# A change to a kernel

A Trainium2 kernel in raw Bass. Each change is traced through the code before it is run; then its result is given, and at the end why.

## The inputs

From the reference program:

~~~python
kernel_name = 'mk_gps_d2_gnn_r16_cf0e25'
~~~

The reference program's inputs, by name, type and shape:

~~~text
x: float32 [3125, 256]
src: int32 [100000]
dst: int32 [100000]
edge_weight: float32 [100000]
L0_gnn_eps: float32 [1]
L0_gnn_W1: float32 [256, 512]
L0_gnn_b1: float32 [512]
L0_gnn_W2: float32 [512, 256]
L0_gnn_b2: float32 [256]
L0_gnn_gamma: float32 [256]
L0_gnn_beta: float32 [256]
L0_mix_t: float32 [4]
L0_mix_w_qkv: float32 [256, 384]
L0_mix_mem_kv: float32 [2, 4, 32, 4]
L0_mix_w_out: float32 [128, 256]
L0_mix_b_out: float32 [256]
L0_mix_g_out: float32 [256]
L0_mix_g_pre: float32 [256]
L0_ffn_Wg: float32 [8, 256]
L0_ffn_bg: float32 [8]
L0_ffn_W1: float32 [8, 1024, 256]
L0_ffn_b1: float32 [8, 1024]
L0_ffn_W2: float32 [8, 256, 1024]
L0_ffn_b2: float32 [8, 256]
L1_gnn_W1: float32 [256, 256]
L1_gnn_b1: float32 [256]
L1_gnn_W2: float32 [256, 256]
L1_gnn_b2: float32 [256]
L1_mix_w_qkv: float32 [1536, 256]
L1_mix_w_out: float32 [256, 512]
L1_mix_b_out: float32 [256]
L1_ffn_Wr: float32 [256, 8]
L1_ffn_W1s: float32 [256, 1024]
L1_ffn_b1s: float32 [1024]
L1_ffn_W2s: float32 [1024, 256]
L1_ffn_b2s: float32 [256]
L1_ffn_W1p: float32 [8, 256, 1024]
L1_ffn_b1p: float32 [8, 1024]
L1_ffn_W2p: float32 [8, 1024, 256]
L1_ffn_b2p: float32 [8, 256]
~~~

## The kernel

This version passes the check below. Parts that the changes do not touch are left out, as marked.

~~~python
from contextlib import ExitStack
import concourse.bass as bass
from concourse import mybir
F32 = mybir.dt.float32
I32 = mybir.dt.int32
BF16 = mybir.dt.bfloat16
F32R = mybir.dt.float32r
U32 = mybir.dt.uint32
ALU = mybir.AluOpType
ACT = mybir.ActivationFunctionType
AX = mybir.AxisListType.X
N = 3125
D = 256
T = 25
NP = T * 128
LAST = N - (T - 1) * 128
LANES = 16
STEPS = (3, 4, 7, 7, 4, 6, 6, 8, 4)
SETS = len(STEPS)
FIRST = tuple(sum(STEPS[:i]) for i in range(SETS + 1))
SP_ = FIRST[-1]
ET = LANES * SP_
EDGES = (0, 6, 12, 18, 22, 25)
BANDS = len(EDGES) - 1
BW = 768
PW = 640
BLK = NP * 128
ZEROED = (2, 4, 8, 11, 13, 16, 19, 23, 25)
READY = (2, 4, 6, 7, 8)
NSLOT = 32
TS = 256
HID = 1024
P1 = 2 * HID + 8
P2 = 8 * D + D
ENGINES = ("pe", "dve", "act", "pool", "sp")
def flat(waits):
    out = []
    for w in waits:
        if isinstance(w, list):
            out += flat(w)
        elif w is not None:
            out.append(w)
    return out
def width(band):
    return 128 * (EDGES[band + 1] - EDGES[band])
class Plan:
    def __init__(self, sem):
        self.sem = sem
        self.q = {e: [] for e in ENGINES}
        self.count = {}
        self.handles = {}
    def bump(self, name, by):
        if name not in self.handles:
            self.handles[name] = self.sem(name)
        self.count[name] = self.count.get(name, 0) + by
        return (name, self.count[name])
    def do(self, en, fn, *waits, inc=True):
        tok = self.bump("s_" + en, 1) if inc else None
        self.q[en].append((flat(waits), fn, "s_" + en if inc else None, 1))
        return tok
    def dma(self, en, slot, out, in_, *waits, **kw):
        tok = self.bump("d_" + slot, 16)
        self.q[en].append((flat(waits), lambda e: e.dma_start(out, in_, **kw), "d_" + slot, 16))
        return tok
    def raw_dma(self, en, slot, fn, *waits):
        tok = self.bump("d_" + slot, 16)
        self.q[en].append((flat(waits), fn, "d_" + slot, 16))
        return tok
    def code(self, en, fn, *waits):
        self.q[en].append((flat(waits), fn, None, 0))
    def emit(self, en, e):
        seen = {}
        for waits, fn, s, by in self.q[en]:
            need = {}
            for name, v in waits:
                need[name] = max(need.get(name, 0), v)
            for name, v in need.items():
                if seen.get(name, 0) < v:
                    e.wait_ge(self.handles[name], v)
                    seen[name] = v
            ins = fn(e)
            if s is not None:
                ins.then_inc(self.handles[s], by)
class Ring:
    def __init__(self, bufs):
        self.bufs = bufs
        self.free = [[] for _ in bufs]
        self.held = [False] * len(bufs)
        self.i = -1
    def take(self):
        n = len(self.bufs)
        self.i = next(i % n for i in range(self.i + 1, self.i + 1 + n) if not self.held[i % n])
        self.held[self.i] = True
        return self.i, self.bufs[self.i], self.free[self.i]
    def give(self, i, *toks):
        self.held[i] = False
        self.free[i] = list(toks)
    def after(self, *toks):
        for f in self.free:
            f += flat(toks)
    def last(self):
        return flat(self.free)
def gps_kernel(nc, a, out):
    ctx = ExitStack()
    with ctx:
        at = {}
        def sb(name, shape, dt=F32):
            at[name] = nc.sbuf_base
            return ctx.enter_context(nc.sbuf_tensor(name, shape, dt))
        def rounded(name, n, first=0):
            return nc.alloc_sbuf_tensor_at(f"{name}_r{first}", [128, n], F32R, offset=at[name] + 4 * first)
        def dram(name, shape):
            return nc.dram_tensor(name, shape, F32, kind="Internal").ap()
        P = Plan(lambda name: ctx.enter_context(nc.semaphore(name)))
        do, dma = P.do, P.dma
        A = dram("adj", (NP * NP + LANES * 128, 2))
        AW = dram("adjw", (NP, NP))
        XD = dram("xd", (NP + 128, D))
        Y = dram("y", (NP + 128, D))
        X = sb("X", [128, T, D])
        XN = sb("XN", [128, T, D])
        XT = sb("XT", [128, 2, NP])
        H = sb("H", [128, 2, NP])
        WB = sb("WB", [128, 2 * (P1 + P2)])
        ABUF = [WB[:, i * 2 * BW:(i + 1) * 2 * BW] for i in range(4)]
        CBUF = [WB[:, (8 + i) * BW:(9 + i) * BW] for i in range(3)]
        WBr, XNr = rounded("WB", 8 * PW), rounded("XN", T * D)
        SPLIT = [WBr[:, i * 2 * PW:(i + 1) * 2 * PW] for i in range(4)]
        RAW = [WB[:, (8 + i) * PW:(9 + i) * PW] for i in range(4)]
        DR = sb("DR", [128, NP])
        R1 = sb("R1", [128, 2, 8 * TS])
        SC = sb("SC", [128, 4, 512])
        CB = sb("CB", [128, 128 * 4 + 8 + 1 + 32 + 2 + LANES + 2 + 128 + T + 1])
# ... lines 134 to 140 left out
        none = CB[:, 685 + LANES + T:686 + LANES + T]
        ones = sb("ones", [128, 128])
        wa = sb("wa", [128, 2048])
        wb_ = sb("wb_", [128, 2048])
        w1 = wa[:, 0:1024].rearrange("p (c n) -> p c n", c=2)
        w2 = wa[:, 1024:2048].rearrange("p (c n) -> p c n", c=4)
        wkv = wa[:, :].rearrange("p (c n) -> p c n", c=2)
        gw = wb_[:, 0:768].rearrange("p (c n) -> p c n", c=2)
        wo0 = wb_[:, 768:1024]
        wq = wb_[:, 0:1024].rearrange("p (c n) -> p c n", c=4)
        wo1 = wb_[:, 1024:2048].rearrange("p (c n) -> p c n", c=4)
        wg = [sb(f"wg{i}", [128, 2, 8]) for i in range(2)]
        gc = [sb(f"gc{i}", [128, 2, D]) for i in range(2)]
        cols = sb("cols", [128, 20])
        b1c, b2c, gac, bec = cols[:, 0:4], cols[:, 4:6], cols[:, 6:8], cols[:, 8:10]
        gprec, gb1, gb2, epsc = cols[:, 10:12], cols[:, 12:14], cols[:, 14:16], cols[:, 16:17]
        rows = sb("rows", [128, 3 * D + 8])
        bout0, gout0, bout1 = rows[:, 0:D], rows[:, D:2 * D], rows[:, 2 * D:3 * D]
        bg = rows[:, 3 * D:3 * D + 8]
        small = sb("small", [128, 1000])
        bankt = [ctx.enter_context(nc.psum_tensor(f"bank{i}", [128, 512], F32)) for i in range(8)]
        B = Ring([b[:, :] for b in bankt])
# ... lines 163 to 166 left out
        srcf = edge[:, NP:NP + ET]
        srci = edge[:, NP + ET:NP + 2 * ET].bitcast(I32)
        dsti = edge[:, NP + 2 * ET:NP + 3 * ET].bitcast(I32)
        wc = DR[:, 0:5 * ET // 2].bitcast(BF16).rearrange("p (t c) -> p t c", c=5)
        rest = DR[:, 5 * ET // 2:7 * ET // 2]
        keyi = SC[:, 2:4, :].rearrange("p a n -> p (a n)")[:, 0:ET].bitcast(I32)
        spots = (5504 + 224, 2304 + 352, 5504, 2304 + 128, 2304, 6016 + 192, 6016, 2816 + 128, 2816)
        vals = [edge[:, o:o + 2 * LANES * STEPS[b]] for b, o in enumerate(spots)]
        flagi = sb("flagi", [1, 1], I32)
        t_edge = [dma("act", "e0", srci, a["src"]), dma("act", "e1", dsti, a["dst"]),
                  dma("act", "e2", ewf, a["ew"])]
# ... lines 178 to 184 left out
        def cload(name, dst, src):
            return dma("act", name, dst, src)
        t_g = [cload("w_w1", w1, a["g_w1"].rearrange("(c p) n -> p c n", p=128)),
               cload("w_w2", w2, a["g_w2"].rearrange("(c p) n -> p c n", p=128))]
        t_gw = cload("w_qkv", gw, a["m_wqkv"].rearrange("(c p) n -> p c n", p=128))
        t_wo0 = cload("w_wo0", wo0, a["m_wout"])
# ... lines 191 to 200 left out
        memk = small[:, 900:904]
        memkT = sb("memkT", [4, 128])
        memvT = sb("memvT", [4, 129])
        tmv = do("dve", lambda e: e.memset(memvT[:, 128:129], 1.0))
        t_mem = [cload("mk", memk, a["m_mk"]), cload("mkT", memkT[:, :], a["m_mkT"]),
# ... lines 206 to 210 left out
        def fill(view, src):
            zt.append(dma("sp", f"z{len(zt) % 8}", view, src, t_zero, t_diag, zt[-8] if len(zt) >= 8 else None))
# ... lines 213 to 238 left out
        def by_set(v, b, order):
            o = FIRST[b] * LANES
            return v[:, o:o + STEPS[b] * LANES].rearrange(order, l=LANES)
# ... lines 242 to 322 left out
        def scatter_all(e):
            lane = [P.handles[f"d_lane{l}"] for l in range(LANES)]
            band = P.handles["s_band"]
            apart = e.value_load(flagi[0:1, 0:1], min_val=0, max_val=1)
            def wait(toks):
                for name, v in flat([toks]):
                    e.wait_ge(P.handles[name], v)
            def steps(one_at_a_time):
                if one_at_a_time:
                    wait(t_band[-1])
                for b in range(SETS):
                    if not one_at_a_time:
                        wait(t_band[ZEROED[b] - 1])
                    for s in range(STEPS[b]):
                        n = FIRST[b] + s
                        wait(t_run.get((b, s)))
                        for l in range(LANES):
                            if s:
                                e.wait_ge(lane[l], 16 * n)
                            if one_at_a_time and (s or l):
                                e.wait_ge(lane[(l - 1) % LANES], 16 * (n + 1) if l else 16 * n)
                            c = n * LANES + l
                            e.indirect_dma_start(
# ... lines 346 to 364 left out
        rstd = small[:, 300:325]
        def rsqrt_of(dst, src, *waits, add=0.0, mul=1.0, low=None):
            if low is None:
                t = do("dve", lambda e: e.tensor_scalar(dst, src, mul, add, ALU.mult, ALU.add), *waits)
                t = do("act", lambda e: e.sqrt(dst, dst), t)
            else:
                t = do("act", lambda e: e.sqrt(dst, src), *waits)
                t = do("dve", lambda e: e.tensor_scalar(dst, dst, low, None, ALU.max), t)
            return do("dve", lambda e: e.reciprocal(dst, dst), t)
# ... lines 374 to 379 left out
            def scores(g, tt):
                for t in range(g, min(g + 4, T)):
                    for c in range(2):
                        score = do("pe", lambda e, t=t, c=c: e.matmul(
                            gb[:, t * 8:t * 8 + 8], XT[:, c, t * 128:(t + 1) * 128], wg[gate][:, c, :],
                            start=(c == 0), stop=(c == 1)), gfr, tt, t_wg, inc=(c == 1))
                return score
# ... lines 387 to 424 left out
        QK = [WB[:, t * qkw:(t + 1) * qkw] if t < 22 else qk_hi[:, (t - 22) * qkw:(t - 21) * qkw] for t in range(T)]
# ... lines 426 to 521 left out
        to, tsq = [], None
# ... lines 523 to 587 left out
            def parts_of(n):
                ri, rb, rfr = raw.take()
                band, st = divmod(n, T)
                tl = dma("sp", f"rw{ri}", rb, AW[st * 128:(st + 1) * 128, band * PW:(band + 1) * PW], rfr, t_aw)
                si, sbuf, sfr = split.take()
                ah, al = sbuf[:, 0:PW], sbuf[:, PW:2 * PW]
                th_ = do("act", lambda e: e.copy(ah, rb), tl, sfr)
                tl_ = do("dve", lambda e: e.tensor_tensor(al, rb, ah.bitcast(F32), ALU.subtract), th_)
                raw.give(ri, tl_)
                ahead.append((si, ah, al, [th_, tl_]))
# ... lines 598 to 623 left out
        def degree(st, band, av, tl):
            d = DR[:, 128 * EDGES[band]:128 * EDGES[band + 1]]
            if st == 0:
                dlast[band] = do("dve", lambda e: e.tensor_copy(d, av[:, :, 0]), tl, t_prep)
            else:
                dlast[band] = do("dve", lambda e: e.tensor_tensor(d, d, av[:, :, 0], ALU.add), tl, dlast[band])
            return dlast[band]
        dcol = small[:, 860:885]
        t_dc, t_m = [], {}
        def degrees(band):
            w = width(band) // 2
            for j in range(2):
# ... lines 636 to 638 left out
                t = do("pe", lambda e, bk=bk, d=d: e.matmul(bk[:, 0:w], ones[:, :], d, start=True, stop=True), fr, dlast[band])
                t1 = do("dve", lambda e, bk=bk, d=d: e.tensor_scalar(d, bk[:, 0:w], 1e-30, None, ALU.max), t)
                t2 = do("dve", lambda e, bk=bk, m=m: e.tensor_scalar(m, bk[:, 0:w], 0.0, None, ALU.is_gt), t, t_mix0, t_m.get(j))
                B.give(bi, t1, t2)
                t1 = do("act", lambda e, d=d: e.sqrt(d, d), t1)
# ... lines 644 to 652 left out
        def gin(c, n0, w, bk, tm):
            t = do("dve", lambda e: e.scalar_tensor_tensor(H[:, c, n0:n0 + w], XT[:, c, n0:n0 + w], epsc, bk[:, 0:w],
                                                           ALU.mult, ALU.add), tm, te1, t_prep, tt)
            gin_done.setdefault(n0, []).append(t)
            return t
# ... lines 658 to 660 left out
        def batch_stats(band):
            w = width(band) // 2
            for j in range(2):
                n0 = 128 * EDGES[band] + j * w
                for c in range(2):
                    t_bst[c].append(do("dve", lambda e, c=c, n0=n0, j=j: e.bn_stats(
                        bst[:, c, 2 * band + j, :], H[:, c, n0:min(N, n0 + w)]), t_lay[c, n0], t_mix0))
        hr = Ring([R1[:, i, 0:2 * BW].rearrange("p (h n) -> p h n", h=4) for i in range(2)])
        th2, t_lay, t_bst = [], {}, [[], []]
        def layers(band):
            w = width(band) // 2
            for n0 in (128 * EDGES[band], 128 * EDGES[band] + w):
                hi, hb, hfr = hr.take()
                tr = []
                for hc in range(4):
                    bi, bk, fr = B.take()
                    for c in range(2):
                        t = do("pe", lambda e, bk=bk, hc=hc, c=c, n0=n0: e.matmul(
                            bk[:, 0:w], w1[:, c, hc * 128:(hc + 1) * 128], H[:, c, n0:n0 + w],
                            start=(c == 0), stop=(c == 1)), fr, gin_done[n0], t_g, inc=(c == 1))
                    t = do("act", lambda e, bk=bk, hc=hc, hb=hb: e.activation(
                        hb[:, hc, 0:w], bk[:, 0:w], ACT.Relu, bias=b1c[:, hc:hc + 1]), t, hfr, t_cols, t_mix0, t_zread)
                    B.give(bi, t)
                    tr.append(t)
                for c in range(2):
                    bi, bk, fr = B.take()
                    for hc in range(4):
                        t = do("pe", lambda e, bk=bk, hc=hc, c=c, hb=hb: e.matmul(
                            bk[:, 0:w], w2[:, hc, c * 128:(c + 1) * 128], hb[:, hc, 0:w],
                            start=(hc == 0), stop=(hc == 3)), fr, tr, inc=(hc == 3))
                    t2 = do("act", lambda e, bk=bk, c=c, n0=n0: e.activation(
                        H[:, c, n0:n0 + w], bk[:, 0:w], ACT.Identity, bias=b2c[:, c:c + 1]), t)
# ... lines 693 to 710 left out
        for j in range(T):
# ... lines 712 to 715 left out
            tbn[j] = tb
        def add_turned(src, ready, waits, done):
            def tile(t):
                if t not in done:
                    t0, n = t // 2 * 2, min(2, T - t // 2 * 2)
                    bi, bk, fr = B.take()
                    for j in range(n):
                        for c in range(2):
                            tp = do("pe", lambda e, j=j, c=c: e.transpose(
                                bk[:, j * D + c * 128:j * D + (c + 1) * 128], src[:, c, (t0 + j) * 128:(t0 + j + 1) * 128], ident),
                                fr, ready if isinstance(ready, list) else [ready[t0 + n - 1], ready[t0]], inc=(j == n - 1 and c == 1))
                    tp = do("dve", lambda e: e.tensor_tensor(
                        X[:, t0:t0 + n, :], X[:, t0:t0 + n, :], bk[:, 0:n * D].rearrange("p (t d) -> p t d", d=D), ALU.add), tp, waits)
                    B.give(bi, tp)
                    for j in range(n):
                        done[t0 + j] = tp
                return done[t]
            return tile
        tx = {}
        add = add_turned(H, tbn, t_mix0, tx)
        tei = sb("tei", [1, NSLOT], I32)
        slot_i = sb("slot_i", [128, 2 * NSLOT], I32)
        slot_p = sb("slot_p", [128, 2 * NSLOT])
        xn = XN[:, :, :].rearrange("p t d -> p (t d)")
        def store(to, src, ready, name):
            return [dma("sp", f"{name}{g}", to[g * 640:(g + 1) * 640, :].rearrange("(t p) d -> p t d", p=128),
                        src[:, 5 * g:5 * g + 5, :], ready[5 * g:5 * g + 5]) for g in range(5)]
        def route(layer, gate, free, got):
            bi, bk, tm = gate
            yield
            b8 = [xn[:, 200 * i:200 * (i + 1)].rearrange("p (t k) -> p t k", k=8) for i in range(10)]
            S, M8, I8, O1, O2, O, RK, TP, E0, E1 = b8
            c25 = [xn[:, 2000 + 32 * i:2000 + 32 * i + T] for i in range(8)]
            e8 = [xn[:, 2256 + 8 * i:2264 + 8 * i] for i in range(8)]
            ohh = xn[:, 0:576]
            pp = [xn[:, 2608 + 50 * i:2658 + 50 * i].rearrange("p (k t) -> p k t", k=2) for i in range(6)]
            prob, pos, hi, lo, plow = pp[0:5]
            hii = pp[5].bitcast(I32)
            phigh = XNr[:, 2912:2962].rearrange("p (k t) -> p k t", k=2)
            if layer == 0:
                t = do("dve", lambda e, bk=bk: e.tensor_tensor(
                    S, bk[:, 0:200].rearrange("p (t k) -> p t k", k=8), bg.unsqueeze(1).to_broadcast([128, T, 8]), ALU.add),
                    tm, free, t_rows)
                B.give(bi, t)
            else:
                t = do("dve", lambda e, bk=bk: e.tensor_reduce(
                    c25[0], bk[:, 0:200].rearrange("p (t k) -> p t k", k=8), AX, ALU.max), tm, free)
                t = do("dve", lambda e, bk=bk: e.tensor_tensor(
                    S, bk[:, 0:200].rearrange("p (t k) -> p t k", k=8),
# ... lines 765 to 774 left out
            for k, ok, m in ((0, O1, m1), (1, O2, m2)):
                t = do("dve", lambda e, src=src, m=m: e.tensor_reduce(m, src, AX, ALU.max), t)
                t = do("dve", lambda e, src=src, m=m: e.tensor_tensor(
                    TP, src, m.unsqueeze(2).to_broadcast([128, T, 8]), ALU.is_equal), t)
# ... lines 779 to 787 left out
            tm8 = to = t
            if layer == 0:
                t = do("dve", lambda e: e.tensor_tensor(c25[1], m2, m1, ALU.subtract), tm8)
                t = do("act", lambda e: e.activation(c25[1], c25[1], ACT.Exp), t)
                t = do("dve", lambda e: e.tensor_scalar(c25[2], c25[1], 1.0, None, ALU.add), t)
                t = do("dve", lambda e: e.reciprocal(prob[:, 0, :], c25[2]), t)
                tpr = [do("dve", lambda e: e.tensor_tensor(prob[:, 1, :], prob[:, 0, :], c25[1], ALU.mult), t)]
            else:
                t = do("dve", lambda e: e.tensor_tensor(c25[2], m1, m2, ALU.add), tm8)
                t = do("dve", lambda e: e.reciprocal(c25[2], c25[2]), t)
# ... lines 798 to 815 left out
            B.give(bi, trk)
            tsc = [do("dve", lambda e, k=k: e.tensor_tensor_scan(
                TP[:, :, k], ones[:, 0:T], E0[:, :, k], 0.0, ALU.mult, ALU.add), tc) for k in range(8)]
            yield
            cnt, cf, inc8, st8, end8 = e8[0], e8[1], e8[2], e8[3], e8[4]
            ci = e8[5].bitcast(I32)
            t = do("dve", lambda e: e.tensor_scalar(cnt, TP[:, T - 1, :], float(TS - 1), None, ALU.add), tsc)
            t = do("dve", lambda e: e.tensor_copy(ci, cnt), t)
            t = do("dve", lambda e: e.tensor_scalar(ci, ci, 8, 8, ALU.logical_shift_right, ALU.logical_shift_left), t)
            t = do("dve", lambda e: e.tensor_copy(cf, ci), t)
            t = do("dve", lambda e: e.tensor_tensor_scan(end8, ones[:, 0:8], cf, 0.0, ALU.mult, ALU.add), t)
            tst = do("dve", lambda e: e.tensor_tensor(st8, end8, cf, ALU.subtract), t)
            cmp = xn[0:1, 2320:2320 + 8 * NSLOT].rearrange("p (i k) -> p i k", k=8)
            t2 = do("dve", lambda e: e.tensor_tensor(
                cmp, starts[0:1, 0:NSLOT].unsqueeze(2).to_broadcast([1, NSLOT, 8]),
                end8[0:1, :].unsqueeze(1).to_broadcast([1, NSLOT, 8]), ALU.is_ge), t, free)
            ef = xn[0:1, 2576:2576 + NSLOT]
            t2 = do("dve", lambda e: e.tensor_reduce(ef, cmp, AX, ALU.add), t2)
            t2 = do("dve", lambda e: e.tensor_scalar(ef, ef, 7.0, None, ALU.min), t2)
            got["tte"] = do("dve", lambda e: e.tensor_copy(tei[0:1, :], ef), t2, free)
            yield
            t = do("dve", lambda e: e.tensor_tensor(TP, TP, E0, ALU.subtract), tsc, tst)
            t = do("dve", lambda e: e.tensor_tensor(TP, TP, RK, ALU.add), t, trk)
            t = do("dve", lambda e: e.tensor_tensor(TP, TP, st8.unsqueeze(1).to_broadcast([128, T, 8]), ALU.add), t)
            tp = []
            for k, ok in ((0, O1), (1, O2)):
                t1 = do("dve", lambda e, ok=ok: e.tensor_tensor(ok, ok, TP, ALU.mult), t)
                tp.append(do("dve", lambda e, ok=ok, k=k: e.tensor_reduce(pos[:, k, :], ok, AX, ALU.add), t1))
            t = do("dve", lambda e: e.tensor_copy(hii, pos), tp)
            t = do("dve", lambda e: e.tensor_scalar(hii, hii, 7, None, ALU.logical_shift_right), t)
            t = do("dve", lambda e: e.tensor_copy(hi, hii), t)
            t = do("dve", lambda e: e.scalar_tensor_tensor(lo, hi, -128.0, pos, ALU.mult, ALU.add), t, tp)
            yield
            bi, bk, fr = B.take()
            tm, used = None, [None, None]
            for n in range(2 * T // 5):
                k, t0 = n // 5, n % 5 * 5
                one = XNr[:, 2976 + n % 2 * 640:3616 + n % 2 * 640].rearrange("p (n m) -> p n m", m=128)
                val = XNr[:, 4256 + n % 2 * 960:5216 + n % 2 * 960].rearrange("p (n j m) -> p n j m", j=3, m=64)
                eqh = xn[:, n % 2 * 320:n % 2 * 320 + 320].rearrange("p (n m) -> p n m", m=64)
                fr2 = used[n % 2]
                t2 = do("dve", lambda e, k=k, t0=t0, eqh=eqh: e.tensor_tensor(
                    eqh, hi[:, k, t0:t0 + 5].unsqueeze(2).to_broadcast([128, 5, 64]),
                    iota[:, 0:64].unsqueeze(1).to_broadcast([128, 5, 64]), ALU.is_equal), t, fr2)
                tl = [do(en, lambda e, t0=t0, j=j, v=v, val=val, eqh=eqh: e.tensor_tensor(
                    val[:, :, j, :], eqh, v[:, t0:t0 + 5].unsqueeze(2).to_broadcast([128, 5, 64]), ALU.mult),
                    t2, fr2, tpr, t_cb) for en, j, v in
                    (("pool", 1, phigh[:, k, :].bitcast(F32)), ("pool", 2, plow[:, k, :]), ("dve", 0, number))]
                t1 = do("dve", lambda e, k=k, t0=t0, one=one: e.tensor_tensor(
                    one, lo[:, k, t0:t0 + 5].unsqueeze(2).to_broadcast([128, 5, 128]),
                    iota.unsqueeze(1).to_broadcast([128, 5, 128]), ALU.is_equal), t, fr2)
                yield
                for i in range(5):
                    tm = do("pe", lambda e, bk=bk, i=i, one=one, val=val, m=5 * n + i: e.matmul(
                        bk[:, 0:192], one[:, i, :], val[:, i, :, :].rearrange("p j m -> p (j m)"), start=(m == 0), stop=(m == 2 * T - 1)),
                        fr, t1, tl, inc=(i == 4))
                used[n % 2] = tm
            tmm = [tm]
            yield
# ... lines 875 to 880 left out
            t2 = do("dve", lambda e: e.tensor_copy(slot_i[:, :], g64), t2, free)
            got["slot"] = [t1, t2, tmm[0]]
        PC = 2 * HID
        wbr2, hr_, xtr, drr = rounded("WB", 2 * PC, P1 + P2), rounded("H", 2 * NP), rounded("XT", 2 * PC), rounded("DR", PC)
        r1r, war, scr = rounded("R1", 2 * PC), rounded("wa", PC), rounded("SC", 4 * TS)
        raw1, raw2 = WB[:, 0:P1], WB[:, P1:P1 + P2]
        b1s = [WB[:, P1 + P2 + 2 * PC + 8 * i:P1 + P2 + 2 * PC + 8 * i + 8] for i in range(2)]
        b2s = [rows[:, i * D:(i + 1) * D] for i in range(2)]
        def piece(t, i):
            return t[:, i * PC:(i + 1) * PC]
        yob_ = Ring(yob)
        def experts(layer, pack, fun, steps, got, tt, t_rows_, free, shared=None):
            xt = XT[:, :, :].rearrange("p c n -> p (c n)")
            e0, e1, e2 = ((piece(xtr, 0), piece(xtr, 1), xt[:, 2 * PC:3 * PC]) if layer == 0 else
                          (drr[:, :], war[:, :], wb_[:, :]))
            w1s = Ring([(piece(wbr2, 0), piece(wbr2, 1), b1s[0]), (piece(XNr, 0), piece(XNr, 1), b1s[1])])
            w2s = Ring([(piece(r1r, 0), piece(r1r, 1), b2s[0]), (piece(hr_, 0), piece(XNr, 2), b2s[1])])
            hid = Ring([(piece(hr_, 1), piece(hr_, 2)), (e0, e1)])
            stage = Ring([e2[:, i * 512:(i + 1) * 512] for i in range(4)])
            xs = Ring([(scr[:, 0:2 * TS], scr[:, 2 * TS:4 * TS])])
            yin = Ring([SC[:, 2, :], SC[:, 3, :]])
            raw = Ring([raw1[:, 0:HID], raw1[:, HID:]]), Ring([raw2[:, 0:HID], raw2[:, HID:]])
            for r in (w1s, w2s, hid, stage, xs, yin, *raw):
                r.after(free)
            puts, last = [], list(flat([t_rows_]))
            def load(half, i):
                chunks = []
                for lo, hi in ((0, HID), (HID, P1)) if half == 0 else ((P1, P1 + HID), (P1 + HID, P1 + P2)):
                    wi, wb, wfr = raw[half].take()
                    def start(e, wb=wb, lo=lo, hi=hi):
                        ex = slice(8, 9) if i is None else bass.ds(e.value_load(tei[0:1, i:i + 1], min_val=0, max_val=7), 1)
                        return e.dma_start(wb, pack[ex, :, lo:hi].rearrange("o p k -> p (o k)"))
                    chunks.append((wi, wb, P.raw_dma("sp", f"w{half}{wi}", start, wfr, got["tte"] if i is not None else None)))
                return chunks
            def parts(half, chunks, low="pool"):
                wi, (h, l, b), wfr = (w1s, w2s)[half].take()
                ready = []
                for k, (ri, rb, tl) in enumerate(chunks):
                    o = slice(k * HID, (k + 1) * HID)
                    th_ = do("act", lambda e, rb=rb, o=o: e.copy(h[:, o], rb[:, 0:HID]), tl, wfr)
                    tb = do("act", lambda e, rb=rb: e.copy(b, rb[:, HID:]), tl, wfr) if k else None
                    tl_ = do(low if half else "dve", lambda e, rb=rb, o=o: e.tensor_tensor(
                        l[:, o], rb[:, 0:HID], h[:, o].bitcast(F32), ALU.subtract), th_)
                    raw[half].give(ri, tl_, tb)
                    ready += flat([th_, tl_, tb])
                    if half:
                        add_rows(k)
                return wi, h, l, b, ready
            def first(w, x, width):
                _, wh, wl, b, tw = w
                xh, xl, tx = x
                hi, (hh, hl), hfr = hid.take()
                tr = []
                for hp in range(4):
                    bi, bk, fr = B.take()
                    for q in range(2):
                        hc = 2 * hp + q
                        for c in range(2):
                            for n, (u, v) in enumerate(((wh, xh), (wh, xl), (wl, xh))):
                                t = do("pe", lambda e, bk=bk, q=q, c=c, hc=hc, u=u, v=v, n=n: e.matmul(
                                    bk[:, q * TS:q * TS + width], u[:, c * HID + hc * 128:c * HID + (hc + 1) * 128],
                                    v[:, c * width:(c + 1) * width], start=(c == 0 and n == 0), stop=(c == 1 and n == 2)),
                                    fr, tw, tx, inc=(q == 1 and c == 1 and n == 2))
                    si, sb_, sfr = stage.take()
                    for q in range(2):
                        hc = 2 * hp + q
                        ta = do("act", lambda e, bk=bk, q=q, hc=hc, sb_=sb_: e.activation(
                            sb_[:, q * width:(q + 1) * width], bk[:, q * TS:q * TS + width], fun, bias=b[:, hc:hc + 1]),
                            t, sfr)
                    B.give(bi, ta)
                    o = slice(2 * hp * width, 2 * (hp + 1) * width)
                    t1 = do("dve", lambda e, sb_=sb_, o=o: e.tensor_copy(hh[:, o], sb_[:, 0:2 * width]), ta, hfr)
                    t1 = do("dve", lambda e, sb_=sb_, o=o: e.tensor_tensor(
                        hl[:, o], sb_[:, 0:2 * width], hh[:, o].bitcast(F32), ALU.subtract), t1)
                    stage.give(si, t1)
                    tr.append(t1)
                return hi, hh, hl, tr, t, ta
            def second(w, h, width, done, last):
                wi, wh, wl, b, tw = w
                hi, hh, hl, tr = h[0:4]
                bi, bk, fr = B.take()
                for s in range(width // 128):
                    for hc in range(8):
                        for n, (u, v) in enumerate(((hh, wh), (hh, wl), (hl, wh))):
                            t = do("pe", lambda e, s=s, hc=hc, u=u, v=v, n=n: e.matmul(
                                bk[:, s * D:(s + 1) * D], u[:, hc * width + s * 128:hc * width + (s + 1) * 128],
                                v[:, hc * D:(hc + 1) * D], start=(hc == 0 and n == 0), stop=(hc == 7 and n == 2)),
                                fr, tr, tw, inc=(s == width // 128 - 1 and hc == 7 and n == 2))
                hid.give(hi, t)
                td = done(bk, t, b)
                B.give(bi, td)
                if last:
                    w2s.give(wi, td)
            def halves(src, ready, width):
                xi, (xh, xl), xfr = xs.take()
                t1 = do("dve", lambda e: e.tensor_copy(xh[:, 0:2 * width], src), ready, xfr)
                t2 = do("dve", lambda e: e.tensor_tensor(xl[:, 0:2 * width], src, xh[:, 0:2 * width].bitcast(F32), ALU.subtract), t1)
                return xi, xh, xl, t2
            def tokens(i):
                yi, yb, yfr = yin.take()
                for q in range(2):
                    ty = P.raw_dma("pool", f"yin{yi}", lambda e, q=q: e.indirect_dma_start(
                        yb[:, q * D:(q + 1) * D], None, XD, bass.IndirectOffsetOnAxis(ap=slot_i[:, 2 * i + q:2 * i + q + 1], axis=0)),
                        yfr, got["slot"], t_rows_, t_zread)
                return yi, yb, ty
            def add_rows(q):
                if puts:
                    i, oi, ob, ts = puts[0]
                    last[:] = [P.raw_dma("pool", "add", lambda e: e.indirect_dma_start(
                        Y, bass.IndirectOffsetOnAxis(ap=slot_i[:, 2 * i + q:2 * i + q + 1], axis=0), ob[:, q, :], None,
                        compute_op=ALU.add), ts, last, t_zread)]
                    if q:
                        yob_.give(oi, last[0])
                        puts.pop(0)
            def turned(y):
                yi, yb, ty = y
                bi, bk, fr = B.take()
                for s in range(2):
                    for c in range(2):
                        t = do("pe", lambda e, s=s, c=c: e.transpose(
                            bk[:, c * TS + s * 128:c * TS + (s + 1) * 128],
                            yb[:, s * D + c * 128:s * D + (c + 1) * 128], ident), fr, ty, inc=(s == 1 and c == 1))
                yin.give(yi, t)
                x = halves(bk, t, TS)
                B.give(bi, x[3])
                return x
            def done(i):
                def put(bk, t, b2):
                    oi, ob, ofr = yob_.take()
                    td = do("dve", lambda e: e.tensor_tensor(
                        ob[:, :, :], bk.rearrange("p (s d) -> p s d", s=2),
                        b2.unsqueeze(1).to_broadcast([128, 2, D]), ALU.add), t, ofr)
                    ts = [do("act", lambda e, q=q: e.activation(
                        ob[:, q, :], ob[:, q, :], ACT.Copy, scale=slot_p[:, 2 * i + q:2 * i + q + 1]), td, got["slot"]) for q in range(2)]
                    puts.append((i, oi, ob, ts))
                    return td
                return put
            pend = None
            if shared is not None:
                s1 = parts(0, load(0, None))
                s2 = parts(1, load(1, None), "dve")
            def begin():
                for _ in steps:
                    pass
                w1s.free[1] += flat([got["slot"]])
                w2s.free[1] += flat([got["slot"]])
                l1, l2 = load(0, 0), load(1, 0)
                y = tokens(0)
                w1 = [parts(0, l1)]
                return w1, load(0, 1), l2, y
            if shared is None:
                w1, l1, l2, y = begin()
            else:
                for i in range(13):
                    width = TS if i < 12 else 128
                    if i == 0:
                        x = halves(XT[:, :, 0:TS], tt, TS)
                    h = first(s1, x[1:], width)
                    xs.give(x[0], h[4])
                    if i < 12:
                        x = halves(XT[:, :, (i + 1) * TS:min((i + 2) * TS, NP)], tt, TS if i < 11 else 128)
                    next(steps, None)
                    if i == 10:
                        w1, l1, l2, y = begin()
                    if pend:
                        second(*pend)
                    next(steps, None)
                    pend = (s2, h, width, lambda bk, t, b2, i=i, width=width: shared(i, width, bk, t, b2), i == 12)
                w1s.give(s1[0], h[4], h[5])
            x = turned(y)
            w1.append(parts(0, l1))
            l1 = load(0, 2)
            y = tokens(1)
            for i in range(NSLOT):
                w = w1.pop(0)
                h = first(w, x[1:], TS)
                w1s.give(w[0], h[4], h[5])
                xs.give(x[0], h[4])
                if i + 1 < NSLOT:
                    x = turned(y)
                if i + 2 < NSLOT:
                    y = tokens(i + 2)
                    w1.append(parts(0, l1))
                if i + 3 < NSLOT:
                    l1 = load(0, i + 3)
                w2 = parts(1, l2)
                if i + 1 < NSLOT:
                    l2 = load(1, i + 1)
                if pend:
                    second(*pend)
                pend = (w2, h, TS, done(i), True)
            second(*pend)
            while puts:
                add_rows(0)
                add_rows(1)
            return last, [r.last() for r in (w1s, w2s, hid, stage, xs, yin, *raw)]
        def fetch(to, waits):
            got = [dma("sp", f"back{g}", to[:, 5 * g:5 * g + 5, :],
                       Y[g * 640:(g + 1) * 640, :].rearrange("(t p) d -> p t d", p=128), waits) for g in range(5)]
            return [got[t // 5] for t in range(T)]
        tn, tt, gate = norm(add, [th], [th], 0)
        tx = [tx[t] for t in range(T)]
        w16 = small[:, 0:32].rearrange("p (c g) -> p c g", c=2)
        wkv4 = wkv.rearrange("p c (g d) -> p c g d", d=64)
        t = do("dve", lambda e: e.tensor_reduce(w16, wkv4, AX, ALU.add), t_wkv, t_prep)
        t = do("dve", lambda e: e.tensor_scalar(w16, w16, 1.0 / 64, None, ALU.mult), t)
        t_wkvc = [do("dve", lambda e, c=c: e.tensor_tensor(
            wkv4[:, c], wkv4[:, c], w16[:, c].unsqueeze(2).to_broadcast([128, 16, 64]), ALU.subtract), t) for c in range(2)]
        t_y = store(Y, X, tx, "sy")
        t_xd = store(XD, XN, tn, "sx")
        got = {}
        steps = route(0, gate, [t_xd, tt], got)
        tst, u = experts(0, a["f0_pack"], ACT.Relu, steps, got, tt, [t_y, t_xd], [tt, tx, th, t_dc, ablk.last(), wblk.last()])
        split.after(u)
        raw.after(u)
# ... lines 1096 to 1110 left out
        def xt_parts(g):
            o = slice(g * 512, min((g + 1) * 512, NP))
            for c in range(2):
                t = do("act", lambda e, c=c: e.copy(xth[:, c, o], XT[:, c, o]), tt[g], u)
                t_xt.setdefault(g, []).append(do("dve", lambda e, c=c: e.tensor_tensor(
                    xtl[:, c, o], XT[:, c, o], xth[:, c, o].bitcast(F32), ALU.subtract), t))
        def mix_a(t):
# ... lines 1118 to 1121 left out
            for c2 in range(2):
                bi, bk, fr = B.take()
                for c in range(2):
                    for n, (x, w) in enumerate(((xth, kvh), (xth, kvl), (xtl, kvh))):
                        tm = do("pe", lambda e, bk=bk, c=c, c2=c2, x=x, w=w, n=n: e.matmul(
                            bk, x[:, c, t * 128:(t + 1) * 128], w[:, c, c2 * 512:(c2 + 1) * 512],
                            start=(c == 0 and n == 0), stop=(c == 1 and n == 2)), fr, t_xt[t // 4], t_kv, inc=(c == 1 and n == 2))
                tsq.append(do("act", lambda e, bk=bk, c2=c2: e.activation(
                    sq[:, c2 * 512:(c2 + 1) * 512], bk, ACT.Square), tm, sfr, u))
# ... lines 1131 to 1138 left out
        def mix_b(t):
            ki, kb_, g8, bi, bk, tm, tv, t2 = live.pop(t)
            r = 128 if t < T - 1 else LAST
            t2 = do("act", lambda e: e.sqrt(g8, g8), t2)
            t2 = do("dve", lambda e: e.reciprocal(g8, g8), t2)
            t2 = do("dve", lambda e: e.tensor_tensor(
                kb_[:, 0:512].rearrange("p (g d) -> p g d", d=64), bk.rearrange("p (g d) -> p g d", d=64),
                g8.unsqueeze(2).to_broadcast([128, 8, 64]), ALU.mult), t2, tm, u)
            B.give(bi, t2)
            live[t] = (ki, kb_, r, tv, t2)
        def mix_c(t):
            ki, kb_, r, tv, t2 = live.pop(t)
            for j in range(4):
                td = do("pe", lambda e, j=j: e.matmul(
                    dt4[:, j, :], kb_[0:r, 512 + j * 128:512 + (j + 1) * 128], kb_[0:r, j * 128:(j + 1) * 128],
                    start=(t == 0 and j == 0), stop=(t == T - 1), skip_group_check=True), t2, tv, afr, inc=(j == 3))
            kvb.give(ki, td)
            return td
        xt_parts(0)
        for t in range(T + 3):
# ... lines 1159 to 1162 left out
            if t < T:
                mix_a(t)
                if t % 4 == 0 and t + 4 < T:
                    xt_parts(t // 4 + 1)
        split.after(tdot)
# ... lines 1168 to 1183 left out
        for c in range(2):
            bi, bk, fr = B.take()
            for j in range(4):
                t1 = do("pe", lambda e, bk=bk, j=j, c=c: e.matmul(
                    bk[:, 0:D], wq[:, j, c * 128:(c + 1) * 128], rj[:, j, :], start=(j == 0), stop=(j == 3)),
                    fr, trj, t_wq, inc=(j == 3))
            t1 = do("dve", lambda e, bk=bk, c=c: e.tensor_copy(mw[:, c, :], bk[:, 0:D]), t1)
            B.give(bi, t1)
            tmw.append(t1)
        txa = []
        for t in range(T):
            bi, bk, fr = B.take()
            for c in range(2):
                t1 = do("pe", lambda e, bk=bk, t=t, c=c: e.matmul(
                    bk[:, 0:D], XT[:, c, t * 128:(t + 1) * 128], mw[:, c, :], start=(c == 0), stop=(c == 1)),
                    fr, tmw, inc=(c == 1))
            t1 = do("dve", lambda e, bk=bk, t=t: e.tensor_tensor(X[:, t, :], X[:, t, :], bk[:, 0:D], ALU.add), t1, tn[t])
            B.give(bi, t1)
# ... lines 1202 to 1223 left out
        cs = Ring([SC[:, i, 0:BW // 2] for i in range(2)])
        def conv(k, before, waits):
            def evac(c, n0, w, bk, tm):
                i, s, sfr = cs.take()
                s = s[:, 0:w]
                t = do("dve", lambda e: e.tensor_tensor(s, bk[:, 0:w], DR[:, n0:n0 + w], ALU.mult), tm, sfr, waits)
                t2 = do("dve", lambda e: e.tensor_scalar(s, s, 0.9, b9[:, k, c:c + 1], ALU.mult, ALU.add), t, tb9)
                t2 = do("dve", lambda e: e.scalar_tensor_tensor(H[:, c, n0:n0 + w], before[:, c, n0:n0 + w], 0.1, s,
                                                               ALU.mult, ALU.add), t2, waits)
                cs.give(i, t2)
                return t, t2
            return evac
# ... lines 1236 to 1245 left out
        got = {}
        steps = route(1, gate, [t_xd, tt, txa, tst], got)
        def shared(i, width, bk, t, b2):
            n = width // 128
            xv = X[:, 2 * i:2 * i + n, :]
            t = do("dve", lambda e: e.tensor_tensor(
                xv, bk[:, 0:n * D].rearrange("p (t d) -> p t d", d=D), b2.unsqueeze(1).to_broadcast([128, n, D]), ALU.add), t, tn, t_y)
            tx[2 * i:2 * i + n] = [t] * n
            return tx[2 * i]
# ... lines 1255 to 1265 left out
        def _(e):
            P.emit("sp", e)
        @block.scalar
        def _(e):
            P.emit("act", e)
        @block.gpsimd
        def _(e):
            P.emit("pool", e)
        @block.vector
        def _(e):
            P.emit("dve", e)
        @block.tensor
        def _(e):
            P.emit("pe", e)
def _layout(i):
    import numpy as np
    f = {k: np.asarray(v) for k, v in i.items()}
    def tiles(v, fill):
        pad = np.full(ET * 128 - v.shape[0], fill, v.dtype)
        return np.ascontiguousarray(np.concatenate([v, pad]).reshape(ET, 128).T)
    def pcol(v):
        return v.reshape(-1, 128).T
    def pack(w1, b1, w2, b2):
        n = w1.shape[0]
        return np.concatenate([
            w1.reshape(n, 2, 128, HID).transpose(0, 2, 1, 3).reshape(n, 128, 2 * HID),
            b1.reshape(n, 8, 128).transpose(0, 2, 1),
            w2.reshape(n, 8, 128, D).transpose(0, 2, 1, 3).reshape(n, 128, 8 * D),
            np.broadcast_to(b2[:, None, :], (n, 128, D))], axis=2)
# ... lines 1295 to 1325 left out
def kernel(**inputs):
# ... lines 1327 to 1331 left out
    arrays, args = {}, {}
    for name, v in _layout(inputs).items():
        v = _np.ascontiguousarray(v)
        arrays["in_" + name] = v
        args[name] = nc.dram_tensor("in_" + name, v.shape, _mybir.dt.from_np(v.dtype), kind="ExternalInput").ap()
    out = nc.dram_tensor("out_0", (N, D), _mybir.dt.float32, kind="ExternalOutput").ap()
# ... lines 1338 to 1341 left out
~~~

## The check

Each version is built for the chip and then run in the instruction-level simulator with its race detector on. The run must end, and the outputs must be finite and agree with the reference within bounds. A version can fail by a data race, a semaphore race, a deadlock, NaN or inf, wrong values, a read of memory that it has not written, or a refusal by the build. The simulator fills memory that was never written with NaN and refuses most reads of bytes that still belong to an earlier tile. The race detector takes semaphore waits and drains, with what follows from them, as order. Queue order serves between TensorE's matmuls and transposes, except in the row-tile case below; on another engine it does not order a compute instruction's write after an earlier compute instruction's read, whatever the distance. It also counts as data races, when nothing orders them, two engines on one PSUM bank and 32-partition quadrant, reads included; two matmuls from different row tiles of one tiling mode into one bank and quadrant; and two Pool instructions in which different Q7 cores both read or both write the same 16 partitions, the cores being counted from each operand's start partition. A wait on an engine's compute instruction covers its earlier compute instructions. Most reads of SBUF or PSUM bytes last written under another tensor's name are refused, padding included.

## Change 1, to the kernel above

~~~diff
--- before.py
+++ after.py
@@ -1,4 +1,5 @@
 from contextlib import ExitStack
+from itertools import groupby
 import concourse.bass as bass
 from concourse import mybir
 F32 = mybir.dt.float32
@@ -49,6 +50,8 @@
         self.q = {e: [] for e in ENGINES}
         self.count = {}
         self.handles = {}
+        self.tile = None
+        self.guard = {}
     def bump(self, name, by):
         if name not in self.handles:
             self.handles[name] = self.sem(name)
@@ -56,31 +59,67 @@
         return (name, self.count[name])
     def do(self, en, fn, *waits, inc=True):
         tok = self.bump("s_" + en, 1) if inc else None
-        self.q[en].append((flat(waits), fn, "s_" + en if inc else None, 1))
+        self.q[en].append((flat(waits), fn, tok, 1, self.tile))
         return tok
     def dma(self, en, slot, out, in_, *waits, **kw):
         tok = self.bump("d_" + slot, 16)
-        self.q[en].append((flat(waits), lambda e: e.dma_start(out, in_, **kw), "d_" + slot, 16))
+        self.q[en].append((flat(waits), lambda e: e.dma_start(out, in_, **kw), tok, 16, self.tile))
         return tok
     def raw_dma(self, en, slot, fn, *waits):
         tok = self.bump("d_" + slot, 16)
-        self.q[en].append((flat(waits), fn, "d_" + slot, 16))
+        self.q[en].append((flat(waits), fn, tok, 16, self.tile))
         return tok
     def code(self, en, fn, *waits):
-        self.q[en].append((flat(waits), fn, None, 0))
+        self.q[en].append((flat(waits), fn, None, 0, self.tile))
+    def of(self, tile, fn, *args):
+        before, self.tile = self.tile, tile if tile in self.guard else None
+        got = fn(*args)
+        self.tile = before
+        return got
     def emit(self, en, e):
         seen = {}
-        for waits, fn, s, by in self.q[en]:
-            need = {}
-            for name, v in waits:
-                need[name] = max(need.get(name, 0), v)
-            for name, v in need.items():
-                if seen.get(name, 0) < v:
-                    e.wait_ge(self.handles[name], v)
-                    seen[name] = v
+        for tile, run in groupby(self.q[en], key=lambda x: x[4]):
+            run = list(run)
+            if tile is None:
+                self.play(e, run, seen)
+                continue
+            used, tok = self.guard[tile]
+            self.wait(e, [tok], seen)
+            with e.If(e.value_load(used, min_val=0, max_val=1)) as g:
+                inside = dict(seen)
+                self.play(e, run, inside)
+            with g.Else() if hasattr(g, "Else") else e.Else():
+                self.skip(e, run, dict(seen))
+            seen = inside
+    def wait(self, e, waits, seen):
+        need = {}
+        for name, v in waits:
+            need[name] = max(need.get(name, 0), v)
+        for name, v in need.items():
+            if seen.get(name, 0) < v:
+                e.wait_ge(self.handles[name], v)
+                seen[name] = v
+    def play(self, e, run, seen):
+        for waits, fn, tok, by, _ in run:
+            self.wait(e, waits, seen)
             ins = fn(e)
-            if s is not None:
-                ins.then_inc(self.handles[s], by)
+            if tok is not None:
+                ins.then_inc(self.handles[tok[0]], by)
+    def skip(self, e, run, seen):
+        owed = {}
+        def pay():
+            for name, by in owed.items():
+                e.sem_inc(self.handles[name], by)
+            owed.clear()
+        for waits, fn, tok, by, _ in run:
+            if by == 16:
+                waits = waits + [(tok[0], tok[1] - 16)]
+            if any(seen.get(name, 0) < v for name, v in waits):
+                pay()
+            self.wait(e, waits, seen)
+            if tok is not None:
+                owed[tok[0]] = owed.get(tok[0], 0) + by
+        pay()
 class Ring:
     def __init__(self, bufs):
         self.bufs = bufs
@@ -734,6 +773,7 @@
         tx = {}
         add = add_turned(H, tbn, t_mix0, tx)
         tei = sb("tei", [1, NSLOT], I32)
+        filled = sb("filled", [1, 2 * NSLOT], I32)
         slot_i = sb("slot_i", [128, 2 * NSLOT], I32)
         slot_p = sb("slot_p", [128, 2 * NSLOT])
         xn = XN[:, :, :].rearrange("p t d -> p (t d)")
@@ -831,6 +871,8 @@
                 end8[0:1, :].unsqueeze(1).to_broadcast([1, NSLOT, 8]), ALU.is_ge), t, free)
             ef = xn[0:1, 2576:2576 + NSLOT]
             t2 = do("dve", lambda e: e.tensor_reduce(ef, cmp, AX, ALU.add), t2)
+            got["used"] = do("dve", lambda e: e.tensor_scalar(
+                filled[0:1, layer * NSLOT:(layer + 1) * NSLOT], ef, 8.0, None, ALU.is_lt), t2)
             t2 = do("dve", lambda e: e.tensor_scalar(ef, ef, 7.0, None, ALU.min), t2)
             got["tte"] = do("dve", lambda e: e.tensor_copy(tei[0:1, :], ef), t2, free)
             yield
@@ -924,7 +966,7 @@
                     raw[half].give(ri, tl_, tb)
                     ready += flat([th_, tl_, tb])
                     if half:
-                        add_rows(k)
+                        add_half(k)
                 return wi, h, l, b, ready
             def first(w, x, width):
                 _, wh, wl, b, tw = w
@@ -992,6 +1034,9 @@
                     if q:
                         yob_.give(oi, last[0])
                         puts.pop(0)
+            def add_half(q):
+                if puts:
+                    P.of((layer, puts[0][0]), add_rows, q)
             def turned(y):
                 yi, yb, ty = y
                 bi, bk, fr = B.take()
@@ -1024,6 +1069,9 @@
                     pass
                 w1s.free[1] += flat([got["slot"]])
                 w2s.free[1] += flat([got["slot"]])
+                for i in range(2 * N // TS + 1, NSLOT):
+                    o = layer * NSLOT + i
+                    P.guard[layer, i] = filled[0:1, o:o + 1], got["used"]
                 l1, l2 = load(0, 0), load(1, 0)
                 y = tokens(0)
                 w1 = [parts(0, l1)]
@@ -1051,8 +1099,7 @@
             w1.append(parts(0, l1))
             l1 = load(0, 2)
             y = tokens(1)
-            for i in range(NSLOT):
-                w = w1.pop(0)
+            def tile(i, w, x, y, l1, l2):
                 h = first(w, x[1:], TS)
                 w1s.give(w[0], h[4], h[5])
                 xs.give(x[0], h[4])
@@ -1066,13 +1113,16 @@
                 w2 = parts(1, l2)
                 if i + 1 < NSLOT:
                     l2 = load(1, i + 1)
+                return h, x, y, l1, l2, w2
+            for i in range(NSLOT):
+                h, x, y, l1, l2, w2 = P.of((layer, i), tile, i, w1.pop(0), x, y, l1, l2)
                 if pend:
-                    second(*pend)
+                    P.of((layer, i - 1), second, *pend)
                 pend = (w2, h, TS, done(i), True)
-            second(*pend)
+            P.of((layer, NSLOT - 1), second, *pend)
             while puts:
-                add_rows(0)
-                add_rows(1)
+                add_half(0)
+                add_half(1)
             return last, [r.last() for r in (w1s, w2s, hid, stage, xs, yin, *raw)]
         def fetch(to, waits):
             got = [dma("sp", f"back{g}", to[:, 5 * g:5 * g + 5, :],
~~~

### Trace

**Step 1. The hunks, in order.**
- Import: `groupby`.
- `Plan.__init__`: adds `tile` and `guard`.
- `do`, `dma`, `raw_dma`, `code`: each queue entry now holds the whole token and the current tile.
- `of`, `emit`, `wait`, `play`, `skip`: entries are grouped per tile. A guarded run is put in an `If` on a loaded register, and its `Else` pays the semaphore increments by `sem_inc`.
- `filled`: new SBUF tensor [1, 64] int32, 256 bytes per partition.
- `route`: a new DVE `tensor_scalar` from `ef` to `filled`, between the reduce and the `min`.
- `parts` and `add_half`: the row adds are tagged with the tile that owns them.
- `begin`: registers guards for tiles 25 to 31 of each layer.
- Slot loop: the body becomes `tile(...)`, called under `P.of`; `second` is tagged with i - 1.
- Tail: the remaining adds go through `add_half`.

**Step 2. Which tiles are guarded?** `range(2 * N // TS + 1, NSLOT)` is 6250 // 256 + 1 = 25 up to 31, so seven per layer. With 6250 rows and eight experts rounded up to 256, at least 25 tiles are used, so tile 24 always has work. Tiles past the last used one have `starts >= end8` for all eight experts. Then `ef` is 8 and `is_lt 8.0` gives 0. The flag has the right sense.

**Step 3. Is `filled` written before it is read, under its own name?** Layer 0 writes columns 0 to 31 and layer 1 columns 32 to 63. `P.guard[layer, i]` takes column `layer * NSLOT + i`, and `emit` calls `self.wait(e, [tok], seen)` with `got["used"]` before `e.value_load(used, ...)`. `begin` drains `steps` first, so the key exists. The write is fp32 in and int32 out, 1 or 0, in SBUF on DVE, with an immediate scalar. The first-read question closes on that wait line.

**Step 4. The neighbours of the new DVE instruction.** Four instructions stand in a row on the DVE queue:
- R: `tensor_reduce(ef, cmp, AX, ALU.add)`, token `t2`, say s_dve = k.
- U: `tensor_scalar(filled[...], ef, 8.0, None, ALU.is_lt), t2`, token k + 1, kept only in `got["used"]`.
- M: `tensor_scalar(ef, ef, 7.0, None, ALU.min), t2`. Here `t2` is still R's token, k.
- C: `tensor_copy(tei[0:1, :], ef), t2, free`, with M's token k + 2.

U reads `xn[0:1, 2576:2608]` and M writes the same 32 words in place. Does M wait for U? Its only wait is s_dve >= k. U has already waited for k, so `seen` holds k and `emit` puts no wait at all before M. U's value k + 1 is not asked for until C waits for k + 2, after M.

Could something else order the pair? Both are in untagged runs (`self.tile` is None in `route`, called through `next(steps, None)` or `for _ in steps` outside `P.of`), so no `If` or barrier stands between them. Queue order remains, and the check does not accept queue order on DVE for a write after an earlier read, at any distance. The Trainium skill's VectorE page likewise warns that the pipeline flush after a DVE operation is not a data-visibility fence. M's write of `ef` is unordered against U's read, in every build and for both layers.

Before the change M followed R directly, and the wait on `t2` covered everything before it. The new reader came in without its token being added to M's waits. The suspicion therefore stands as a fault.

**Step 5. Does the printed code elsewhere order such pairs?** `TP` is overwritten by `tensor_tensor(TP, TP, E0, ALU.subtract), tsc, tst`. The earlier reader of `TP` is `cnt`, and `tst` descends from it, which orders the two. M has no such descendant of U among its waits.

**Step 6. Grouping and tags.** Within `tile(25)`, `parts(1, l2)` calls `add_half(k)`. While `puts[0][0]` is 23 or 24, `of` sets the tile to None since those are not in `guard`, and then restores it. A run breaks there and resumes under a second `If` on the same flag. Python-side ring state advances once in either case, so slots agree. This closes on `before, self.tile = ...` and `self.tile = before`.

**Step 7. Can the skip path deadlock?** `skip` pays `owed` before any wait that is not yet seen, then waits, then owes. Each increment of the skipped run is paid after its original waits, so totals match `P.count`. After the branch, `seen = inside`; the `Else` performs the waits listed for the same entries, so the values in `inside` hold there too. No cycle appears.

**Step 8. Are the paid increments ordered behind running work?** For DMA, `waits + [(tok[0], tok[1] - 16)]` makes the previous transfer on that slot land first. For `s_pe`, `s_act` and `s_dve` no such wait on the engine's own last value is added. The Trainium skill's PSUM page says a sequencer-only increment can fire while an earlier engine instruction is still in flight. So a `sem_inc` of s_pe in a skipped tile could let another engine pass a wait meant for the last real matmul, unless a listed wait already covers it. How `sem_inc` and `If` are built is not printed, so this is a possible second fault. It also needs a skipped tile, and it comes after `route`.

**Step 9. Space and operands.** `filled` adds 256 bytes per partition. The total cannot be formed from the printed lines, and the growth is small. `value_load` from an SBUF word is already used on the Pool and SP queues; its use on the PE, ACT and DVE queues is new and no printed line decides it.

**Step 10. Weighing.** The pair in step 4 is met in layer 0's `route`, before any guarded tile runs, and needs no particular data. The semaphore doubt in step 8 comes later and is only possible. The values would probably come out right, because U starts ahead of M, but the race detector should report the unordered read and write of `ef`. The forecast is a data race on SBUF.

Verdict before the run: it fails with a data race (chance of passing: 8 in 100).

### Result

The version failed with a semaphore race.

~~~text
SemaphoreRace: DVE (I-23320) waits for semaphore $132 s_pe >= 952, which can be met by PE (I-33225) (incremented it to 952) and also by PE (I-33301) (incremented it to 954): on hardware the wait may pass after either.
~~~

## Trying a fix

Step 8 found it. DVE waits for `s_pe` at 952. PE's I-33225 raises it there; the later I-33301, likely `skip`'s `sem_inc` by 2, can land first and make 953. Every unit token in `skip` needs its predecessor's wait. Step 4's unordered `ef` pair is mended too.

~~~diff
--- before.py
+++ after.py
@@ -113,6 +113,6 @@
             owed.clear()
         for waits, fn, tok, by, _ in run:
-            if by == 16:
-                waits = waits + [(tok[0], tok[1] - 16)]
+            if tok is not None:
+                waits = waits + [(tok[0], tok[1] - by)]
             if any(seen.get(name, 0) < v for name, v in waits):
                 pay()
@@ -874,5 +874,5 @@
             got["used"] = do("dve", lambda e: e.tensor_scalar(
                 filled[0:1, layer * NSLOT:(layer + 1) * NSLOT], ef, 8.0, None, ALU.is_lt), t2)
-            t2 = do("dve", lambda e: e.tensor_scalar(ef, ef, 7.0, None, ALU.min), t2)
+            t2 = do("dve", lambda e: e.tensor_scalar(ef, ef, 7.0, None, ALU.min), got["used"])
             got["tte"] = do("dve", lambda e: e.tensor_copy(tei[0:1, :], ef), t2, free)
             yield
~~~

Each paid increment now follows the arrival of the value before it, for compute engines as for DMA, so `s_pe` cannot reach 953 before I-33225 counts. The same line covers `s_act`, `s_dve` and `s_pool`. The awaited values are all earlier on the same queue, so no new cycle arises. `min` now waits for the reader of `ef`. The remaining risk is another fault in the branches, or in the order of a `sem_inc` against later real work. Chance of passing: 72 in 100.

The patched version stopped with an error in the simulator.

~~~text
RuntimeError: Attempt to update semaphore #177 d_yin1 but it's being used by a software dma
~~~

### A second try, on top of the first

The semaphore race is no longer reported and the run now stops later or elsewhere, so the first cause is likely cured and another fault shows. Semaphore `d_yin1` belongs to the row gathers that `tokens` issues on Pool, a software DMA. In a skipped tile, `skip` books 16 under that name in `owed`, and `pay` raises it with `e.sem_inc`. The simulator refuses such an update from a sequencer on a semaphore that a software DMA uses. The line of change 1 that books DMA tokens in `owed` sets it off, and `d_yin0` and `d_add` meet it too. The repair can supply the 16 by a DMA from the same queue. A one-word copy of the loaded flag serves, into a separate word for each semaphore. Untagging the scatters instead would add stale `ob` rows. The queues of SP get the same treatment for `d_w00` to `d_w11`.

~~~diff
--- before.py
+++ after.py
@@ -53,4 +53,5 @@
         self.tile = None
         self.guard = {}
+        self.cells = {}
     def bump(self, name, by):
         if name not in self.handles:
@@ -90,5 +91,5 @@
                 self.play(e, run, inside)
             with g.Else() if hasattr(g, "Else") else e.Else():
-                self.skip(e, run, dict(seen))
+                self.skip(e, run, dict(seen), used)
             seen = inside
     def wait(self, e, waits, seen):
@@ -106,5 +107,5 @@
             if tok is not None:
                 ins.then_inc(self.handles[tok[0]], by)
-    def skip(self, e, run, seen):
+    def skip(self, e, run, seen, used):
         owed = {}
         def pay():
@@ -118,5 +119,8 @@
                 pay()
             self.wait(e, waits, seen)
-            if tok is not None:
+            if by == 16:
+                c = self.cells.setdefault(tok[0], len(self.cells))
+                e.dma_start(self.spare[0:1, c:c + 1], used).then_inc(self.handles[tok[0]], 16)
+            elif tok is not None:
                 owed[tok[0]] = owed.get(tok[0], 0) + by
         pay()
@@ -775,4 +779,5 @@
         tei = sb("tei", [1, NSLOT], I32)
         filled = sb("filled", [1, 2 * NSLOT], I32)
+        P.spare = sb("spare", [1, 8], I32)
         slot_i = sb("slot_i", [128, 2 * NSLOT], I32)
         slot_p = sb("slot_p", [128, 2 * NSLOT])
~~~

No sequencer raises a DMA semaphore any more. Seven names meet the skip path, four on SP and three on Pool, so eight words suffice. Each copy waits for the preceding value of its own semaphore, which orders two writes of one word, and it reads a flag already waited for. The new tensor takes 32 bytes a partition before padding. Risks are a limit on mixing plain and indirect DMAs under one semaphore, and races around the compute `sem_inc` that earlier stops hid. Chance of passing: 66 in 100.

The patched version passed the check.

The pass confirms the patched version as a whole; it was not run on a chip. It cures both reported faults. It also adds more order than needed: a wait before each unit payment splits the sums that `pay` could have made. The first try's "Every unit token in `skip` needs its predecessor's wait" is thus too strong: a sum needs only to follow the engine's unfinished work. A skipped tile also still issues one-word copies. The second try's "No sequencer raises a DMA semaphore any more" holds only for `sem_inc`: by the Trainium skill's DMA page, a one-element DMA from SP runs on one DMA engine, and the sequencer itself writes the other 15 of the 16. No run shows that SP's semaphores needed them or that the `min` needed its new wait. What stale `ob` rows would do rests on left-out lines.

## Why change 1 failed

The first rule comes from the message: an increment that a wait does not count, and by which the wait can also be met, must be ordered after that wait, or after the increments that the wait counts. Step 8 and the first try account for it. Before the change, the printed `emit` raised a semaphore only by `then_inc` on the instruction itself, so no payment could overtake running work.

The second rule comes from the simulator: a semaphore that a software DMA uses may not be updated by `sem_inc`. The transfers that `raw_dma` puts on Pool use such semaphores. The wait under `if by == 16:` made the previous transfer land but left the means of payment wrong. A small DMA on the same queue, issued after that wait, supplies the 16.

A chip could meet the first fault too: the Trainium skill's PSUM page says a sequencer-only increment can fire with the matmul in flight. DVE could then read a bank early, giving stale sums or a collision (not run).

The trace in hindsight. Step 8 held the first fault: "no such wait on the engine's own last value is added". It was left open with "unless a listed wait already covers it" and ranked below step 4. `if by == 16:` and `e.sem_inc` already showed that a skipped compute entry waits only for its listed inputs, which need not cover PE's own last matmul.

Step 4's finding follows from the check's stated rule, but step 10 wrongly forecast that the run would report it. No run did, and its mend went in with the first try, so the patched version's pass does not prove it.

Step 7 matched totals and inputs, not the order of payments against unfinished work. Step 8 asked of the DMA entries only whether the previous transfer had landed, not whether `sem_inc` may touch their semaphores at all. That was the second fault.

To carry over. When a skipped branch pays an engine's semaphore from its sequencer, check that the payment is ordered after the engine's own unfinished increments, or after every wait that it could satisfy too early. A wait for that semaphore's previous value is one way, and another wait that covers the same work serves as well. Waits on the skipped instructions' inputs need not cover it. Check also that the semaphore may be paid that way: one that a software DMA uses may not.
